# A change to a kernel

A Trainium2 kernel in Tile for eight cores. Each change is traced through the code before it is run; then its result is given, and at the end why.

## The kernel

This version passes the check below.

~~~python
import numpy as np
import ml_dtypes
import concourse.bass as bass
from concourse import mybir
from concourse.libnrt import get_dma_mask_from_physical, logical_to_physical_core_id, PhysicalAddress
BF = mybir.dt.bfloat16
F32 = mybir.dt.float32
ALU = mybir.AluOpType
ACTF = mybir.ActivationFunctionType
AX = mybir.AxisListType
NT = 16
H = 16
CHUNKS = [(0, 512), (512, 768), (768, 1024)]
def input_shard_spec():
    return {"L0_attn_x": (("core_a", "core_b"), None, None)}
def _tables():
    bf = ml_dtypes.bfloat16
    ident = np.eye(128, dtype=np.float32)
    J = np.zeros((128, 128), np.float32)
    for s in range(4):
        for d in range(16):
            for a in range(2):
                J[32 * s + 16 * a + d, 32 * s + d] = 1.0
                J[32 * s + 16 * a + d, 32 * s + 16 + d] = 1.0
    const = np.concatenate([ident, J], axis=1).astype(bf)
    inv = 1.0 / 10000.0 ** (np.arange(0, 16, 2, dtype=np.float32) / 16)
    rope = np.zeros((2, 128, 2048), np.float32)
    mask = np.zeros((2, 128, 64), np.float32)
    for p in range(2):
        pos = np.zeros(2048)
        for j in range(NT):
            i = 64 * j + np.arange(64)
            pos[128 * j:128 * j + 64] = 2 * i + p
            pos[128 * j + 64:128 * j + 128] = 2 * i + 1 - p
        ang = pos[None, :].astype(np.float32) * np.repeat(inv, 2)[:, None]
        for s in range(4):
            rope[p, 32 * s:32 * s + 16] = np.cos(ang)
            rope[p, 32 * s + 16:32 * s + 32] = np.sin(ang)
        c = np.arange(64)[None, :]
        r = np.arange(64)[:, None]
        mask[p, :64] = r <= c
        mask[p, 64:] = (r <= c) if p == 1 else (r < c)
    sel = np.zeros((8, 8, 128), np.float32)
    for e in range(8):
        sel[e, e] = 1.0
    return const, rope.astype(bf), mask.astype(bf), sel.astype(bf)
def kernel(tc, ins, outs):
    nc = tc.nc
    const_np, rope_np, mask_np, sel_np = _tables()
    const_d = nc.inline_tensor(const_np, name="const_tab")
    rope_d = nc.inline_tensor(rope_np, name="rope_tab")
    mask_d = nc.inline_tensor(mask_np, name="mask_tab")
    sel_d = nc.inline_tensor(sel_np.reshape(8, 1024), name="sel_tab")
    x = ins["L0_attn_x"]
    out = outs[0]
    sb = tc.sbuf_pool(name="sb", bufs=1)
    wk_pool = tc.sbuf_pool(name="wk", bufs=2)
    p_pool = tc.sbuf_pool(name="pp", bufs=5)
    ps_s = tc.psum_pool(name="ps_s", bufs=3)
    ps_acc = tc.psum_pool(name="ps_acc", bufs=1)
    ps_m = tc.psum_pool(name="ps_m", bufs=1)
    with sb as sb, wk_pool as wk, p_pool as pp, ps_s as ps_s, ps_acc as ps_acc, ps_m as ps_m:
        _body(tc, nc, ins, out, x, const_d, rope_d, mask_d, sel_d, sb, wk, pp, ps_s, ps_acc, ps_m)
def _body(tc, nc, ins, out, x, const_d, rope_d, mask_d, sel_d, sb, wk, pp, ps_s, ps_acc, ps_m):
    V, A, G, T, S = nc.vector, nc.scalar, nc.gpsimd, nc.tensor, nc.sync
    const = sb.tile([128, 256], BF, name="const")
    ident = const[:, 0:128]
    Jm = const[:, 128:256]
    rope = sb.tile([128, 2048], BF, name="rope")
    mask = sb.tile([128, 64], BF, name="mask")
    sel = sb.tile([8, 1024], BF, name="sel")
    xt = sb.tile([128, NT, 256], BF, name="xt")
    xh = sb.tile([128, NT, 256], BF, name="xh")
    XT = sb.tile([128, 2, 2048], BF, name="XT")
    KT = [sb.tile([128, 2048], BF, name=f"KT{g}") for g in range(4)]
    QT = [sb.tile([128, 1024], BF, name=f"QT{g}") for g in range(4)]
    VP = sb.tile([128, NT, H, 32], BF, name="VP")
    xres = sb.tile([128, 8, 256], BF, name="xres")
    bo_b = sb.tile([128, 256], BF, name="bo_b")
    wq = sb.tile([128, 2, 256], BF, name="wq")
    wkk = sb.tile([128, 2, 256], BF, name="wkk")
    wv = sb.tile([128, 2, 256], BF, name="wv")
    wo = sb.tile([128, 2, 256], BF, name="wo")
    WqT = sb.tile([128, 2, 4, 4, 32], BF, name="WqT")
    WkT = sb.tile([128, 2, 4, 4, 32], BF, name="WkT")
    WvT = sb.tile([128, 2, 256], BF, name="WvT")
    WoT = sb.tile([128, 2, 256], BF, name="WoT")
    w1 = sb.tile([128, 2, 8, 128], BF, name="w1")
    w2 = sb.tile([128, 8, 256], BF, name="w2")
    b1r = sb.tile([8, 128], BF, name="b1r")
    b1 = sb.tile([128, 8], F32, name="b1")
    b2 = sb.tile([8, 256], BF, name="b2")
    rc = sb.tile([8, 2, 256], BF, name="rc")
    WRT = sb.tile([128, 2, 2, 8], BF, name="WRT")
    stat = sb.tile([128, NT, 6], F32, name="stat")
    mv = sb.tile([128, NT, 2], F32, name="mv")
    vp1 = sb.tile([128, NT], F32, name="vp1")
    rstd = sb.tile([128, NT], F32, name="rstd")
    expm = sb.tile([128, 16], F32, name="expm")
    mine = sb.tile([128, 8, 256], BF, name="mine")
    land = sb.tile([128, 8, 8, 256], BF, name="land")
    res1 = sb.tile([128, 8, 256], F32, name="res1")
    gT = sb.tile([8, 1024], BF, name="gT")
    hiT = sb.tile([128, 2, 1024], BF, name="hiT")
    OTS = {q0: [sb.tile([128, q1 - q0], BF, name=f"OT{q0}_{g}") for g in range(4)] for q0, q1 in CHUNKS}
    hs = sb.tile([128, 8, 1024], BF, name="hs")
    p_sp = S.partition_id() % 2
    xv = x[0].rearrange("(j i two) d -> two i j d", two=2, i=64)
    for m in range(4):
        js = slice(4 * m, 4 * m + 4)
        S.dma_start(out=xt[0:64, js, :], in_=xv[bass.ds(p_sp, 1), :, js, :])
        S.dma_start(out=xt[64:128, js, :], in_=xv[bass.ds(1 - p_sp, 1), :, js, :])
        if m == 0:
            S.dma_start(out=rope[:, 0:1024], in_=rope_d[bass.ds(p_sp, 1), :, 0:1024])
        if m == 1:
            S.dma_start(out=mask[:], in_=mask_d[bass.ds(p_sp, 1), :, :])
            S.dma_start(out=rope[:, 1024:2048], in_=rope_d[bass.ds(p_sp, 1), :, 1024:2048])
    xr = x[0].rearrange("(t i two) d -> two i t d", two=2, i=128)
    S.dma_start(out=xres[:], in_=xr[bass.ds(p_sp, 1), :, :, :])
    A.dma_start(out=const[:], in_=const_d[:, :])
    A.dma_start(out=wkk[:], in_=ins["L0_attn_Wk"].rearrange("(h o) i -> o h i", h=2))
    A.dma_start(out=wq[:], in_=ins["L0_attn_Wq"].rearrange("(h o) i -> o h i", h=2))
    A.dma_start(out=wv[:], in_=ins["L0_attn_Wv"].rearrange("(h o) i -> o h i", h=2))
    G.dma_start(out=wo[:], in_=ins["L0_attn_Wo"].rearrange("(h o) i -> o h i", h=2))
    for kf in range(2):
        G.dma_start(out=w1[:, kf], in_=ins["L0_ffn_w1"].rearrange("e (k i) h -> k i e h", k=2)[kf])
    G.dma_start(out=w2[:], in_=ins["L0_ffn_w2"].rearrange("e h d -> h e d"))
    G.dma_start(out=sel[:], in_=sel_d[:, :])
    G.dma_start(out=b1r[:], in_=ins["L0_ffn_b1"][:, :])
    G.dma_start(out=b2[:], in_=ins["L0_ffn_b2"][:, :])
    G.dma_start(out=rc[:, 0, :], in_=ins["L0_ffn_w_route"][:, :])
    G.dma_start(out=rc[:, 1, :], in_=ins["L0_ffn_centroids"][:, :])
    G.dma_start(out=bo_b[:], in_=ins["L0_attn_bo"][None, :].broadcast_to([128, 256]))
    ebase = sb.tile([128, 1], F32, name="ebase")
    G.memset(ebase[:], float(np.e))
    G.memset(expm[:, 0:8], -0.5)
    G.memset(expm[:, 8:16], 0.5)
    G.memset(VP[:, :, :, 16:32], 0.0)
    G.memset(land[:].bitcast(F32), 0.0)
    G.memset(VP[:, :, :, 16:17], 1.0)
    half = [ps_m.tile([128, 2, 256], F32, name="m")]
    turn = [0]
    def mtile(shape, dt=F32):
        ap = half[0][0:shape[0], turn[0], :]
        turn[0] ^= 1
        if dt == BF:
            ap = ap.bitcast(BF)
        n = int(np.prod(shape[1:]))
        ap = ap[:, 0:n]
        if len(shape) == 3:
            return ap.rearrange("p (a b) -> p a b", a=shape[1])
        if len(shape) == 4:
            return ap.rearrange("p (a b c) -> p a b c", a=shape[1], b=shape[2])
        return ap
    def stile(shape, dt=F32):
        return ps_s.tile(shape, dt, name="s", tag="s")
    def prep_qk(w, WT, big):
        pt = big([128, 2, 256], BF)
        for kf in range(2):
            for oh in range(2):
                T.transpose(pt[:, kf, 128 * oh:128 * oh + 128], w[:, oh, 128 * kf:128 * kf + 128], ident)
        src = pt[:].rearrange("p k (h d) -> p (k h) d", d=16)
        dst = WT[:].rearrange("p k g s c -> p (k g s) c")
        A.copy(dst[:, :, 0:16], src)
        A.mul(dst[:, :, 16:32:2], src[:, :, 1:16:2], -1.0)
        A.copy(dst[:, :, 17:32:2], src[:, :, 0:16:2])
    def prep_plain(w, WT, big):
        pt = big([128, 2, 256], BF)
        for kf in range(2):
            for oh in range(2):
                T.transpose(pt[:, kf, 128 * oh:128 * oh + 128], w[:, oh, 128 * kf:128 * kf + 128], ident)
        V.tensor_copy(WT[:], pt[:])
    def ln_stats(m):
        js = slice(4 * m, 4 * m + 4)
        for j in range(4 * m, 4 * m + 4):
            V.bn_stats(stat[:, j, :], xt[:, j, :])
            V.bn_aggr(mv[:, j, :], stat[:, j, :])
        V.tensor_scalar_add(vp1[:, js], mv[:, js, 1], 1e-5)
        G.tensor_tensor(rstd[:, js], vp1[:, js], expm[:, 0:4], ALU.pow)
    def ln_norm(m):
        for j in range(4 * m, 4 * m + 4):
            V.tensor_scalar(xh[:, j, :], xt[:, j, :], mv[:, j, 0:1], rstd[:, j:j + 1], ALU.subtract, ALU.mult)
    def ln_T(m, h, big, eng):
        pt = big([128, 2, 2, 128], BF)
        for jj in range(2):
            for kf in range(2):
                T.transpose(pt[:, kf, jj, :], xh[:, 4 * m + 2 * h + jj, 128 * kf:128 * kf + 128], ident)
        c0 = 512 * m + 256 * h
        evac(eng, XT[:, :, c0:c0 + 256], pt[:].rearrange("p k j t -> p k (j t)"))
    def evac(eng, dst, src):
        if eng == "a":
            A.copy(dst, src)
        else:
            V.tensor_copy(dst, src)
    def k_proj(g, c0, w, big):
        cs = slice(c0, c0 + w)
        ps = big([128, w])
        for kf in range(2):
            T.matmul(ps[:], WkT[:, kf, g].rearrange("p s c -> p (s c)"), XT[:, kf, cs], start=kf == 0, stop=kf == 1)
        V.tensor_tensor(KT[g][:, cs], ps[:], rope[:, cs], ALU.mult)
    def q_proj(g, c0, w, big, eng):
        js = slice(c0 // 64, (c0 + w) // 64)
        ps = big([128, w])
        xo = XT[:].rearrange("p k (j t) -> p k j t", t=128)
        for kf in range(2):
            T.matmul(ps[:], WqT[:, kf, g].rearrange("p s c -> p (s c)"), xo[:, kf, js, 0:64], start=kf == 0, stop=kf == 1)
        km = wk.tile([128, w], BF, name="qm", tag=f"qm{w}")
        ro = rope[:].rearrange("p (j t) -> p j t", t=128)[:, js, 0:64]
        V.tensor_tensor(km[:].rearrange("p (j t) -> p j t", t=64), ps[:].rearrange("p (j t) -> p j t", t=64), ro, ALU.mult)
        yield
        ps2 = big([128, w])
        T.matmul(ps2[:], Jm, km[:], start=True, stop=True)
        evac(eng, QT[g][:, c0:c0 + w], ps2[:])
    def v_proj(j, big):
        ps = big([128, 256])
        for kf in range(2):
            T.matmul(ps[:], XT[:, kf, 128 * j:128 * j + 128], WvT[:, kf, :], start=kf == 0, stop=kf == 1)
        V.tensor_copy(VP[:, j, :, 0:16], ps[:].rearrange("p (h d) -> p h d", d=16))
    def run(gen):
        for _ in gen:
            pass
    def bank_units(q0, q1):
        pieces = []
        for j in range(q1 // 64):
            qs = max(q0, 64 * j)
            pieces.append((j, qs, q1 - qs))
        units, used = [], []
        for pc in pieces:
            for i, u in enumerate(units):
                if used[i] + pc[2] <= 512:
                    u.append((pc, used[i]))
                    used[i] += pc[2]
                    break
            else:
                units.append([(pc, 0)])
                used.append(pc[2])
        return list(zip(units, used))
    acc_cur = {}
    def emit_S(q):
        (q0, q1), g, unit, used = q["chunk"], q["g"], q["unit"], q["used"]
        for j, qs, w in [u[0] for u in unit]:
            ensure(f"K{g}_{j // 4}")
        for m in range(q0 // 256, q1 // 256):
            ensure(f"Q{g}_{m}")
        tiles = [stile([128, 2, 512]) for _ in range(2)]
        for (j, qs, w), off in unit:
            for s in range(4):
                T.matmul(tiles[s // 2][:, s % 2, off:off + w], KT[g][32 * s:32 * s + 32, 128 * j:128 * j + 128],
                         QT[g][32 * s:32 * s + 32, qs:qs + w], start=True, stop=True)
        P = pp.tile([128, 4, 512], BF, name="P")
        q["P"] = P
        for t in range(2):
            A.activation(P[:, 2 * t:2 * t + 2, 0:used], tiles[t][:, :, 0:used], ACTF.Exp, scale=1.0 / 16.0)
        for (j, qs, w), off in unit:
            if 64 * j >= q0:
                G.tensor_tensor(P[:, :, off:off + 64], P[:, :, off:off + 64],
                                mask[:].unsqueeze(1).broadcast_to([128, 4, 64]), ALU.mult)
    def emit_PV(q):
        (q0, q1), g, unit = q["chunk"], q["g"], q["unit"]
        for j, qs, w in [u[0] for u in unit]:
            ensure(f"V{j // 4}")
        if q["first"]:
            acc_cur["t"] = ps_acc.tile([128, 512], F32, name="acc")
        acc = acc_cur["t"]
        n = len(unit)
        for i, ((j, qs, w), off) in enumerate(unit):
            for s in range(4):
                T.matmul(acc[32 * s:32 * s + 32, qs - q0:qs - q0 + w], VP[:, j, 4 * g + s, :],
                         q["P"][:, s, off:off + w], start=q["first"] and i == 0,
                         stop=q["last"] and i == n - 1)
        if q["last"]:
            V.tensor_copy(OTS[q0][g][:, 0:q1 - q0], acc[:, 0:q1 - q0])
            if g == 3:
                done.add(f"O{q0}")
    def tok_tail(t, o, big, OT):
        pt = big([128, 4, 128], BF)
        for g in range(4):
            T.transpose(pt[:, g, :], OT[g][:, o:o + 128], ident)
        pv = pt[:].rearrange("p g (s c) -> p (g s) c", c=32)
        rec = wk.tile([128, 16, 1], F32, name="rec")
        V.reciprocal(rec[:], pv[:, :, 16:17])
        an = wk.tile([128, 16, 16], BF, name="an")
        V.tensor_tensor(an[:], pv[:, :, 0:16], rec[:].broadcast_to([128, 16, 16]), ALU.mult)
        yield
        pt2 = big([128, 2, 128], BF)
        anf = an[:].rearrange("p h d -> p (h d)")
        for kf in range(2):
            T.transpose(pt2[:, kf, :], anf[:, 128 * kf:128 * kf + 128], ident)
        aT = wk.tile([128, 2, 128], BF, name="aT")
        V.tensor_copy(aT[:], pt2[:])
        yield
        po = big([128, 256])
        for kf in range(2):
            T.matmul(po[:], aT[:, kf, :], WoT[:, kf, :], start=kf == 0, stop=kf == 1)
        x1 = res1[:, t, :]
        V.tensor_tensor(x1, po[:], x1, ALU.add)
        st2 = wk.tile([128, 6], F32, name="st2")
        mv2 = wk.tile([128, 2], F32, name="mv2")
        V.bn_stats(st2[:], x1)
        V.bn_aggr(mv2[:], st2[:])
        pin = wk.tile([128, 2], F32, name="pin")
        V.tensor_scalar_add(pin[:, 0:1], mv2[:, 1:2], 1e-5)
        V.tensor_scalar_max(pin[:, 1:2], mv2[:, 1:2], 0.0)
        pw = wk.tile([128, 2], F32, name="pw")
        G.tensor_tensor(pw[:], pin[:], expm[:, 7:9], ALU.pow)
        yield
        xh32 = wk.tile([128, 256], F32, name="xh32")
        V.tensor_scalar(xh32[:], x1, mv2[:, 0:1], pw[:, 0:1], ALU.subtract, ALU.mult)
        hl = wk.tile([128, 2, 256], BF, name="hl")
        G.tensor_copy(hl[:, 0, :], xh32[:])
        G.tensor_tensor(hl[:, 1, :], xh32[:], hl[:, 0, :], ALU.subtract)
        ninv = wk.tile([128, 1], F32, name="ninv")
        V.tensor_scalar(ninv[:], pw[:, 0:1], pw[:, 1:2], 16.0, ALU.mult, ALU.mult)
        V.tensor_scalar_max(ninv[:], ninv[:], 1e-12)
        V.reciprocal(ninv[:], ninv[:])
        yield
        pt3 = big([128, 2, 2, 128], BF)
        for hl_i in range(2):
            for kf in range(2):
                T.transpose(pt3[:, hl_i, kf, :], hl[:, hl_i, 128 * kf:128 * kf + 128], ident)
        loT = wk.tile([128, 2, 128], BF, name="loT")
        V.tensor_copy(hiT[:, :, 128 * t:128 * t + 128], pt3[:, 0])
        V.tensor_copy(loT[:], pt3[:, 1])
        yield
        pr = big([128, 16])
        for i in range(4):
            lt = hiT[:, i % 2, 128 * t:128 * t + 128] if i < 2 else loT[:, i % 2, :]
            T.matmul(pr[:], lt, WRT[:, i % 2].rearrange("p a e -> p (a e)"), start=i == 0, stop=i == 3)
        prs = wk.tile([128, 16], F32, name="prs")
        V.tensor_copy(prs[:], pr[:])
        lg = wk.tile([128, 8], F32, name="lg")
        V.scalar_tensor_tensor(lg[:], prs[:, 8:16], ninv[:], prs[:, 0:8], ALU.mult, ALU.add)
        mx = wk.tile([128, 8], F32, name="mx")
        V.max(mx[:], lg[:])
        dl = wk.tile([128, 1], F32, name="dl")
        V.tensor_tensor(dl[:], mx[:, 1:2], mx[:, 0:1], ALU.subtract)
        ed = wk.tile([128, 1], F32, name="ed")
        G.tensor_tensor(ed[:], ebase[:], dl[:], ALU.pow)
        yield
        ge = wk.tile([128, 2, 8], F32, name="ge")
        om = wk.tile([128, 1], F32, name="om")
        V.tensor_scalar(om[:], ed[:], -1.0, 1.0, ALU.mult, ALU.add)
        V.tensor_scalar(ge[:, 0, :], lg[:], mx[:, 0:1], om[:], ALU.is_ge, ALU.mult)
        V.tensor_scalar(ge[:, 1, :], lg[:], mx[:, 1:2], ed[:], ALU.is_ge, ALU.mult)
        V.tensor_tensor(ge[:, 0, :], ge[:, 0, :], ge[:, 1, :], ALU.add)
        sm = wk.tile([128, 1], F32, name="sm")
        V.tensor_reduce(sm[:], ge[:, 0, :], AX.X, ALU.add)
        V.reciprocal(sm[:], sm[:])
        gb = wk.tile([128, 8], BF, name="gb")
        V.tensor_scalar(gb[:], ge[:, 0, :], sm[:], None, ALU.mult)
        pg = big([8, 128], BF)
        T.transpose(pg[:], gb[:], ident)
        V.tensor_copy(gT[:, 128 * t:128 * t + 128], pg[:])
        yield
    def ffn_up(c0, w, big):
        for e in range(8):
            ph = big([128, 1024])
            for b0 in range(0, w, 512):
                n = min(512, w - b0)
                for kf in range(2):
                    T.matmul(ph[:, b0:b0 + n], w1[:, kf, e, :], hiT[:, kf, c0 + b0:c0 + b0 + n], start=kf == 0, stop=kf == 1)
            A.activation(hs[:, e, c0:c0 + w], ph[:, 0:w], ACTF.Gelu, bias=b1[:, e:e + 1])
    def gate_mul(e, c0, w, big):
        cs = slice(c0, c0 + w)
        pgb = big([128, w])
        T.matmul(pgb[:], sel[:, 128 * e:128 * e + 128], gT[:, cs], start=True, stop=True)
        V.tensor_tensor(hs[:, e, cs], hs[:, e, cs], pgb[:], ALU.mult)
    def ffn_down(t, big):
        ts = slice(128 * t, 128 * t + 128)
        po = big([128, 256])
        for e in range(8):
            T.matmul(po[:], hs[:, e, ts], w2[:, e, :], start=e == 0, stop=False)
        T.matmul(po[:], gT[:, ts], b2[:, :], start=False, stop=True)
        V.tensor_tensor(mine[:, t, :], po[:], res1[:, t, :], ALU.add)
        yield
    done = set()
    tasks = []
    def add(name, gen, deps=()):
        tasks.append((name, gen, deps))
    def step_task(tk):
        try:
            next(tk[1])
        except StopIteration:
            tasks.remove(tk)
            done.add(tk[0])
    def bg_step(n, skip=0):
        ready = [tk for tk in tasks if all(d in done for d in tk[2])]
        for tk in ready[skip:skip + n]:
            step_task(tk)
    def ensure(name):
        while name not in done:
            tk = [t for t in tasks if t[0] == name]
            if not tk:
                raise RuntimeError(name)
            for d in tk[0][2]:
                ensure(d)
            step_task(tk[0])
    def seq(*fns):
        for f in fns:
            r = f()
            if r is not None:
                yield from r
            yield
    def ln_task(m):
        for j in range(4 * m, 4 * m + 4):
            V.bn_stats(stat[:, j, :], xt[:, j, :])
            V.bn_aggr(mv[:, j, :], stat[:, j, :])
            if j % 2:
                yield
        js = slice(4 * m, 4 * m + 4)
        V.tensor_scalar_add(vp1[:, js], mv[:, js, 1], 1e-5)
        G.tensor_tensor(rstd[:, js], vp1[:, js], expm[:, 0:4], ALU.pow)
        yield
        ln_norm(m)
        yield
        ln_T(m, 0, mtile, "v")
        yield
        ln_T(m, 1, mtile, "v")
        yield
    def k_task(g, m):
        for h in range(2):
            k_proj(g, 512 * m + 256 * h, 256, mtile)
            yield
    def q_task(g, m):
        yield from q_proj(g, 256 * m, 256, mtile, "v")
        yield
    def v_task(m):
        for j in range(4 * m, 4 * m + 4):
            v_proj(j, mtile)
            yield
    def prep_task():
        for t in range(0, 8, 2):
            G.tensor_tensor(res1[:, t:t + 2, :], xres[:, t:t + 2, :], bo_b[:].unsqueeze(1).broadcast_to([128, 2, 256]), ALU.add)
        prep_plain(wo, WoT, mtile)
        yield
        pb = mtile([128, 8], BF)
        T.transpose(pb[:], b1r[:], ident[0:8, 0:8])
        V.tensor_copy(b1[:], pb[:])
        yield
        sq = wk.tile([8, 256], F32, name="sq")
        V.tensor_tensor(sq[:], rc[:, 1, :], rc[:, 1, :], ALU.mult)
        ss = wk.tile([8, 1], F32, name="ss")
        V.tensor_reduce(ss[:], sq[:], AX.X, ALU.add)
        G.tensor_tensor(ss[:], ss[:], expm[0:8, 8:9], ALU.pow)
        V.tensor_scalar_max(ss[:], ss[:], 1e-12)
        V.reciprocal(ss[:], ss[:])
        V.tensor_scalar(rc[:, 1, :], rc[:, 1, :], ss[:], None, ALU.mult)
        yield
        pw_ = mtile([128, 2, 2, 8], BF)
        for kf in range(2):
            for a in range(2):
                T.transpose(pw_[:, kf, a, :], rc[:, a, 128 * kf:128 * kf + 128], ident[0:8, 0:8])
        V.tensor_copy(WRT[:], pw_[:])
        yield
    def tail_task(q0, t, big):
        yield from tok_tail(t, 128 * t - q0, big, OTS[q0])
    def gate_task(e, c0, w):
        for b0 in range(c0, c0 + w, 256):
            gate_mul(e, b0, 256, mtile)
            yield
    def down_task(t):
        yield from ffn_down(t, mtile)
        yield
    quads = []
    for ch in CHUNKS:
        us = bank_units(*ch)
        for g in range(4):
            for i, (u, used) in enumerate(us):
                quads.append(dict(chunk=ch, g=g, unit=u, used=used, first=i == 0, last=i == len(us) - 1))
    with tc.manual_schedule():
        for m in range(2):
            ln_stats(m)
        prep_qk(wkk, WkT, stile)
        prep_qk(wq, WqT, stile)
        prep_plain(wv, WvT, stile)
        for m in range(2):
            ln_norm(m)
            for h in range(2):
                ln_T(m, h, stile, "a")
        done.update(["L0", "L1", "K0_0", "K0_1", "Q0_0", "Q0_1"])
        k_proj(0, 0, 512, stile)
        qg = q_proj(0, 0, 512, stile, "a")
        next(qg)
        k_proj(0, 512, 512, stile)
        run(qg)
        add("V0", v_task(0))
        for g in range(1, 4):
            for m in range(2):
                add(f"Q{g}_{m}", q_task(g, m))
                add(f"K{g}_{m}", k_task(g, m))
                if g == 1 and m == 0:
                    add("V1", v_task(1))
        add("L2", ln_task(2))
        add("prep", prep_task())
        for m in (2, 3):
            if m == 3:
                add("L3", ln_task(3), ["L2"])
            add(f"V{m}", v_task(m), [f"L{m}"])
            for g in range(4):
                add(f"K{g}_{m}", k_task(g, m), [f"L{m}"])
                add(f"Q{g}_{m}", q_task(g, m), [f"L{m}"])
        for q0, q1 in CHUNKS[:-1]:
            for t in range(q0 // 128, q1 // 128):
                add(f"T{t}", tail_task(q0, t, mtile), [f"O{q0}", "prep"])
        for e in range(8):
            add(f"G{e}", gate_task(e, 0, 768), ["UP"])
        for t in range(6):
            add(f"D{t}", down_task(t), [f"G{e}" for e in range(8)])
        pend = []
        for q in quads:
            if "UP" not in done and all(f"T{t}" in done for t in range(6)):
                ffn_up(0, 768, stile)
                done.add("UP")
            emit_S(q)
            bg_step(2)
            if len(pend) == 2:
                emit_PV(pend.pop(0))
            bg_step(1)
            pend.append(q)
        for q in pend:
            emit_PV(q)
        for t in (6, 7):
            add(f"T{t}", tail_task(768, t, stile), ["O768", "prep"])
        ensure("T6")
        ensure("T7")
        if "UP" not in done:
            for t in range(6):
                ensure(f"T{t}")
            ffn_up(0, 768, stile)
            done.add("UP")
        ffn_up(768, 256, stile)
        while tasks:
            bg_step(2)
        for e in range(8):
            gate_mul(e, 768, 256, stile)
        for t in (6, 7):
            run(ffn_down(t, stile))
    with tc.collective(replica_groups=[list(range(8))], shared_outs=[land[:]], sems=1) as cc:
        for arm in tc.SwitchCoreId([mybir.EngineType.Pool]):
            r = arm.logical % 8
            base = arm.logical - r
            phys0 = logical_to_physical_core_id(base, arm.node_id_4)
            dst = PhysicalAddress.from_phys(phys0, node_id=arm.node_id_4)
            cc.remote_dma(land[:, r], mine[:], remote_sem=cc.sems[0], pid=dst.pnc, routing_id=dst.rid,
                          dma_engine_mask=get_dma_mask_from_physical(int(arm) % 128, phys0))
            if r == 0:
                n = 0
                for k in range(8):
                    ph = logical_to_physical_core_id(base + k, arm.node_id_4)
                    n += bin(get_dma_mask_from_physical(ph, phys0)).count("1")
                cc.wait_inc(cc.sems[0], n, acquire=[land[:]])
    for r in range(8):
        ov = out[r // 2].rearrange("(t i two) d -> two i t d", i=128, two=2)[r % 2]
        eng = S if r % 2 else A
        eng.dma_start(out=ov, in_=land[:, r])
~~~

## The check

Each version is built for the chip and then run in the instruction-level simulator with its race detector on. The run must end, and the outputs must be finite and agree with the reference within bounds. A version can fail by a data race, a semaphore race, a deadlock, NaN or inf, wrong values, a read of memory that it has not written, or a refusal by the build. The simulator fills memory that was never written with NaN and refuses most reads of bytes that still belong to an earlier tile. Tile gives a tile its slot at its first write; tiles of one tag take their slots in the order in which the code first writes them, while other ready work may be reordered; a deadlock over slots is found when the kernel is built. The race detector takes semaphore waits and drains, with what follows from them, as order. Queue order serves between TensorE's matmuls and transposes, except in the row-tile case below; on another engine it does not order a compute instruction's write after an earlier compute instruction's read, whatever the distance. It also counts as data races, when nothing orders them, two engines on one PSUM bank and 32-partition quadrant, reads included; two matmuls from different row tiles of one tiling mode into one bank and quadrant; and two Pool instructions in which different Q7 cores both read or both write the same 16 partitions, the cores being counted from each operand's start partition. A wait on an engine's compute instruction covers its earlier compute instructions. Most reads of SBUF or PSUM bytes last written under another tensor's name are refused, padding included.

## Change 1, to the kernel above

~~~diff
--- before.py
+++ after.py
@@ -104,40 +104,42 @@
     hiT = sb.tile([128, 2, 1024], BF, name="hiT")
     OTS = {q0: [sb.tile([128, q1 - q0], BF, name=f"OT{q0}_{g}") for g in range(4)] for q0, q1 in CHUNKS}
     hs = sb.tile([128, 8, 1024], BF, name="hs")
+    A.dma_start(out=const[:], in_=const_d[:, :])
+    A.dma_start(out=wkk[:], in_=ins["L0_attn_Wk"].rearrange("(h o) i -> o h i", h=2))
+    A.dma_start(out=wq[:], in_=ins["L0_attn_Wq"].rearrange("(h o) i -> o h i", h=2))
     p_sp = S.partition_id() % 2
     xv = x[0].rearrange("(j i two) d -> two i j d", two=2, i=64)
-    for m in range(4):
+    xr = x[0].rearrange("(t i two) d -> two i t d", two=2, i=128)
+    def load_x(m):
         js = slice(4 * m, 4 * m + 4)
         S.dma_start(out=xt[0:64, js, :], in_=xv[bass.ds(p_sp, 1), :, js, :])
         S.dma_start(out=xt[64:128, js, :], in_=xv[bass.ds(1 - p_sp, 1), :, js, :])
-        if m == 0:
-            S.dma_start(out=rope[:, 0:1024], in_=rope_d[bass.ds(p_sp, 1), :, 0:1024])
-        if m == 1:
-            S.dma_start(out=mask[:], in_=mask_d[bass.ds(p_sp, 1), :, :])
-            S.dma_start(out=rope[:, 1024:2048], in_=rope_d[bass.ds(p_sp, 1), :, 1024:2048])
-    xr = x[0].rearrange("(t i two) d -> two i t d", two=2, i=128)
+    load_x(0)
+    S.dma_start(out=rope[:, 0:512], in_=rope_d[bass.ds(p_sp, 1), :, 0:512])
+    load_x(1)
+    S.dma_start(out=rope[:, 512:1024], in_=rope_d[bass.ds(p_sp, 1), :, 512:1024])
+    S.dma_start(out=wv[:], in_=ins["L0_attn_Wv"].rearrange("(h o) i -> o h i", h=2))
+    S.dma_start(out=mask[:], in_=mask_d[bass.ds(p_sp, 1), :, :])
+    load_x(2)
+    S.dma_start(out=rope[:, 1024:2048], in_=rope_d[bass.ds(p_sp, 1), :, 1024:2048])
+    load_x(3)
     S.dma_start(out=xres[:], in_=xr[bass.ds(p_sp, 1), :, :, :])
-    A.dma_start(out=const[:], in_=const_d[:, :])
-    A.dma_start(out=wkk[:], in_=ins["L0_attn_Wk"].rearrange("(h o) i -> o h i", h=2))
-    A.dma_start(out=wq[:], in_=ins["L0_attn_Wq"].rearrange("(h o) i -> o h i", h=2))
-    A.dma_start(out=wv[:], in_=ins["L0_attn_Wv"].rearrange("(h o) i -> o h i", h=2))
-    G.dma_start(out=wo[:], in_=ins["L0_attn_Wo"].rearrange("(h o) i -> o h i", h=2))
+    S.dma_start(out=wo[:], in_=ins["L0_attn_Wo"].rearrange("(h o) i -> o h i", h=2))
     for kf in range(2):
-        G.dma_start(out=w1[:, kf], in_=ins["L0_ffn_w1"].rearrange("e (k i) h -> k i e h", k=2)[kf])
-    G.dma_start(out=w2[:], in_=ins["L0_ffn_w2"].rearrange("e h d -> h e d"))
-    G.dma_start(out=sel[:], in_=sel_d[:, :])
-    G.dma_start(out=b1r[:], in_=ins["L0_ffn_b1"][:, :])
-    G.dma_start(out=b2[:], in_=ins["L0_ffn_b2"][:, :])
-    G.dma_start(out=rc[:, 0, :], in_=ins["L0_ffn_w_route"][:, :])
-    G.dma_start(out=rc[:, 1, :], in_=ins["L0_ffn_centroids"][:, :])
-    G.dma_start(out=bo_b[:], in_=ins["L0_attn_bo"][None, :].broadcast_to([128, 256]))
+        S.dma_start(out=w1[:, kf], in_=ins["L0_ffn_w1"].rearrange("e (k i) h -> k i e h", k=2)[kf])
+    S.dma_start(out=w2[:], in_=ins["L0_ffn_w2"].rearrange("e h d -> h e d"))
+    S.dma_start(out=bo_b[:], in_=ins["L0_attn_bo"][None, :].broadcast_to([128, 256]))
+    S.dma_start(out=sel[:], in_=sel_d[:, :])
+    S.dma_start(out=b1r[:], in_=ins["L0_ffn_b1"][:, :])
+    S.dma_start(out=b2[:], in_=ins["L0_ffn_b2"][:, :])
+    S.dma_start(out=rc[:, 0, :], in_=ins["L0_ffn_w_route"][:, :])
+    S.dma_start(out=rc[:, 1, :], in_=ins["L0_ffn_centroids"][:, :])
     ebase = sb.tile([128, 1], F32, name="ebase")
     G.memset(ebase[:], float(np.e))
     G.memset(expm[:, 0:8], -0.5)
     G.memset(expm[:, 8:16], 0.5)
-    G.memset(VP[:, :, :, 16:32], 0.0)
-    G.memset(land[:].bitcast(F32), 0.0)
-    G.memset(VP[:, :, :, 16:17], 1.0)
+    dumi = sb.tile([128, 1], F32, name="dumi")
+    A.activation(dumi[:], expm[:, 0:1], ACTF.Exp)
     half = [ps_m.tile([128, 2, 256], F32, name="m")]
     turn = [0]
     def mtile(shape, dt=F32):
@@ -251,8 +253,10 @@
         q["P"] = P
         for t in range(2):
             A.activation(P[:, 2 * t:2 * t + 2, 0:used], tiles[t][:, :, 0:used], ACTF.Exp, scale=1.0 / 16.0)
-        for (j, qs, w), off in unit:
-            if 64 * j >= q0:
+    def emit_mask(q):
+        P = q["P"]
+        for (j, qs, w), off in q["unit"]:
+            if 64 * j >= q["chunk"][0]:
                 G.tensor_tensor(P[:, :, off:off + 64], P[:, :, off:off + 64],
                                 mask[:].unsqueeze(1).broadcast_to([128, 4, 64]), ALU.mult)
     def emit_PV(q):
@@ -303,7 +307,7 @@
         V.tensor_scalar_max(pin[:, 1:2], mv2[:, 1:2], 0.0)
         pw = wk.tile([128, 2], F32, name="pw")
         G.tensor_tensor(pw[:], pin[:], expm[:, 7:9], ALU.pow)
-        yield
+        yield 3
         xh32 = wk.tile([128, 256], F32, name="xh32")
         V.tensor_scalar(xh32[:], x1, mv2[:, 0:1], pw[:, 0:1], ALU.subtract, ALU.mult)
         hl = wk.tile([128, 2, 256], BF, name="hl")
@@ -313,7 +317,7 @@
         V.tensor_scalar(ninv[:], pw[:, 0:1], pw[:, 1:2], 16.0, ALU.mult, ALU.mult)
         V.tensor_scalar_max(ninv[:], ninv[:], 1e-12)
         V.reciprocal(ninv[:], ninv[:])
-        yield
+        yield 3
         pt3 = big([128, 2, 2, 128], BF)
         for hl_i in range(2):
             for kf in range(2):
@@ -336,7 +340,7 @@
         V.tensor_tensor(dl[:], mx[:, 1:2], mx[:, 0:1], ALU.subtract)
         ed = wk.tile([128, 1], F32, name="ed")
         G.tensor_tensor(ed[:], ebase[:], dl[:], ALU.pow)
-        yield
+        yield 3
         ge = wk.tile([128, 2, 8], F32, name="ge")
         om = wk.tile([128, 1], F32, name="om")
         V.tensor_scalar(om[:], ed[:], -1.0, 1.0, ALU.mult, ALU.add)
@@ -377,16 +381,19 @@
     tasks = []
     def add(name, gen, deps=()):
         tasks.append((name, gen, deps))
+    clock = [0]
+    hold = {}
     def step_task(tk):
         try:
-            next(tk[1])
+            hold[tk[0]] = clock[0] + (next(tk[1]) or 1)
         except StopIteration:
             tasks.remove(tk)
             done.add(tk[0])
-    def bg_step(n, skip=0):
-        ready = [tk for tk in tasks if all(d in done for d in tk[2])]
-        for tk in ready[skip:skip + n]:
-            step_task(tk)
+    def bg_step(n):
+        for tk in list(tasks):
+            if n and all(d in done for d in tk[2]) and hold.get(tk[0], 0) <= clock[0]:
+                step_task(tk)
+                n -= 1
     def ensure(name):
         while name not in done:
             tk = [t for t in tasks if t[0] == name]
@@ -410,7 +417,7 @@
         js = slice(4 * m, 4 * m + 4)
         V.tensor_scalar_add(vp1[:, js], mv[:, js, 1], 1e-5)
         G.tensor_tensor(rstd[:, js], vp1[:, js], expm[:, 0:4], ALU.pow)
-        yield
+        yield 3
         ln_norm(m)
         yield
         ln_T(m, 0, mtile, "v")
@@ -428,9 +435,18 @@
         for j in range(4 * m, 4 * m + 4):
             v_proj(j, mtile)
             yield
+    def vset_task():
+        for m in range(1, 4):
+            G.memset(VP[:, 4 * m:4 * m + 4, :, 16:32], 0.0)
+            G.memset(VP[:, 4 * m:4 * m + 4, :, 16:17], 1.0)
+            yield
+        for r in range(8):
+            G.memset(land[:, r].bitcast(F32), 0.0)
+            yield 2
     def prep_task():
-        for t in range(0, 8, 2):
-            G.tensor_tensor(res1[:, t:t + 2, :], xres[:, t:t + 2, :], bo_b[:].unsqueeze(1).broadcast_to([128, 2, 256]), ALU.add)
+        for t in range(8):
+            G.tensor_tensor(res1[:, t, :], xres[:, t, :], bo_b[:], ALU.add)
+            yield
         prep_plain(wo, WoT, mtile)
         yield
         pb = mtile([128, 8], BF)
@@ -442,6 +458,7 @@
         ss = wk.tile([8, 1], F32, name="ss")
         V.tensor_reduce(ss[:], sq[:], AX.X, ALU.add)
         G.tensor_tensor(ss[:], ss[:], expm[0:8, 8:9], ALU.pow)
+        yield 3
         V.tensor_scalar_max(ss[:], ss[:], 1e-12)
         V.reciprocal(ss[:], ss[:])
         V.tensor_scalar(rc[:, 1, :], rc[:, 1, :], ss[:], None, ALU.mult)
@@ -470,9 +487,10 @@
     with tc.manual_schedule():
         for m in range(2):
             ln_stats(m)
+        G.memset(VP[:, 0:4, :, 16:32], 0.0)
+        G.memset(VP[:, 0:4, :, 16:17], 1.0)
         prep_qk(wkk, WkT, stile)
         prep_qk(wq, WqT, stile)
-        prep_plain(wv, WvT, stile)
         for m in range(2):
             ln_norm(m)
             for h in range(2):
@@ -481,8 +499,10 @@
         k_proj(0, 0, 512, stile)
         qg = q_proj(0, 0, 512, stile, "a")
         next(qg)
+        prep_plain(wv, WvT, stile)
         k_proj(0, 512, 512, stile)
         run(qg)
+        add("VS", vset_task())
         add("V0", v_task(0))
         for g in range(1, 4):
             for m in range(2):
@@ -506,19 +526,23 @@
             add(f"G{e}", gate_task(e, 0, 768), ["UP"])
         for t in range(6):
             add(f"D{t}", down_task(t), [f"G{e}" for e in range(8)])
-        pend = []
-        for q in quads:
+        n = len(quads)
+        for i, q in enumerate(quads):
+            clock[0] += 1
             if "UP" not in done and all(f"T{t}" in done for t in range(6)):
                 ffn_up(0, 768, stile)
                 done.add("UP")
             emit_S(q)
+            if i >= 2:
+                emit_mask(quads[i - 2])
             bg_step(2)
-            if len(pend) == 2:
-                emit_PV(pend.pop(0))
+            if i >= 3:
+                emit_PV(quads[i - 3])
             bg_step(1)
-            pend.append(q)
-        for q in pend:
-            emit_PV(q)
+        for i in (n - 2, n - 1):
+            emit_mask(quads[i])
+        for i in (n - 3, n - 2, n - 1):
+            emit_PV(quads[i])
         for t in (6, 7):
             add(f"T{t}", tail_task(768, t, stile), ["O768", "prep"])
         ensure("T6")
@@ -530,6 +554,7 @@
             done.add("UP")
         ffn_up(768, 256, stile)
         while tasks:
+            clock[0] += 1
             bg_step(2)
         for e in range(8):
             gate_mul(e, 768, 256, stile)
~~~

### Trace

**Step 1. Hunks in diff order.**
- DMA hunk: the loads of `const`, `wkk` and `wq` move earlier on the ACT queue. `wv`, `wo`, `w1`, `w2`, `bo_b`, `sel`, `b1r`, `b2` and `rc` move to SP. `rope` is loaded in three pieces.
- The memsets of `VP` and `land` leave the preamble. A tile `dumi` and one Exp into it are added.
- `emit_S` loses the mask multiply, which becomes `emit_mask(q)` on `P`.
- `tok_tail` gets three `yield 3`. `ln_task` and `prep_task` get one each.
- `step_task` and `bg_step` use `clock` and `hold`.
- `vset_task` ("VS") memsets `VP` for m = 1..3 and then `land`. `prep_task` does `res1` in 8 steps.
- Main sequence: `VP` m = 0 memset, later `prep_plain(wv…)`, masks two quads late, PV three quads late, and clock ticks.

**Step 2. DMA hunk.** Does every tile keep a writer before its first read? `rope` columns 0:512, 512:1024 and 1024:2048 cover 2048, and every other tile still has one load. A cast may not go on SP. `sel` is bf16 from `_tables()`. `wkk`, `wq`, `wv` and `xt` were already loaded by HWDGE into bf16 tiles. The dtypes of the FFN inputs are not printed, so nothing is concluded from them. The broadcast repeats only a source, which the Trainium skill's DMA page permits.

**Step 3. `dumi`.** It reads `expm[:, 0:1]`, which `G.memset(expm[:, 0:8], -0.5)` writes first. Nothing reads `dumi`. The value is exp(-0.5), which is finite.

**Step 4. `VP` and `land` memsets.** Can a PV matmul be written before the ones and zeros of its block? VS is first in `tasks`. Trip i=0 (clock 1) steps m=1, i=1 steps m=2, i=2 steps m=3. The first `emit_PV(quads[i - 3])` is at i=3 and reads j ≤ 7, so m ≤ 1. Blocks 2 and 3 are only read from the second chunk on. `land[:, r]` is stepped every second clock from clock 4, eight times, well before the collective. This closes at `if i >= 3:`.

**Step 5. Masks and `pp`.** P(i) is written at trip i, masked at i+2 and read at i+3. In trip i, mask(i-2) is written before PV(i-3), whose own mask was written at i-1. At the end, masks n-2 and n-1 precede the last three PVs. Slot reuse: P(i) takes the slot of P(i-5), whose PV was written at trip i-2. Five slots suffice.

**Step 6. How many tasks now run interleaved?** Before, `ready[skip:skip + n]` gave `bg_step(2)` the first two ready tasks and `bg_step(1)` the first one, so at most two tasks were mid-way, apart from those `ensure` finishes. Now each step sets `hold[tk[0]] = clock[0] + (next(tk[1]) or 1)`. `bg_step(1)` runs in the same clock as `bg_step(2)`, so the first two tasks are held and a third one is stepped. Where a step yields 3, still later tasks are taken for two more clocks. Does any tile live across a yield in a pool of two slots?

**Step 7. Live ranges in `tok_tail`.** `wk` has `bufs=2`, and every T task uses the same tags. Numbering the segments:
- `an`: written in 1, read in 2.
- `aT`: written in 2, read in 3.
- `mv2`, `pw`: written in 3, read in 4, with `yield 3` between.
- `hl`: written in 4, read in 5, with `yield 3` between.
- `ninv`: written in 4, read in 6 by `V.scalar_tensor_tensor(lg[:], prs[:, 8:16], ninv[:], …)`.
- `lg`, `mx`, `ed`: written in 6, read in 7, with `yield 3` between.

So three T tasks at the same stage need three slots where two exist.

**Step 8. Do three T tasks really overlap?** Chunk 0 packs into 5 units, so 20 quads. Chunk 1 has 6 units, 24 quads, and chunk 2 has 8 units, 32 quads. n = 76. O0 is done at `emit_PV(quads[19])`, trip i=22, and T0..T3 are then ready once `prep` is.

Steps ahead of them, with the final StopIteration counted: VS 12, V0 5, Q/K of g 1..3 36, V1 5, L2 7, prep 14, m=2 29, L3 7, m=3 29. That is 144, while the loop offers about 228. T tasks are therefore reached well inside the loop, unless a fault stops the trace sooner. They are also reached while L3 gates the m=3 tasks.

**Step 9. Run T0, T1, T2.** If all three start at clock c, segment 1 of T2 writes `an` before segment 2 of T0 has been written. T2's VectorE write of `an` needs the slot that T0's PE transposes of `anf` release. Those transposes go to the other half of `half[0]`, one PSUM bank, and under the bank tracking they come after T2's read of `pt` in that same VectorE instruction. Each awaits the other.

If T0 and T1 start at c and T2 later:
- T2 at c+1 or c+2: T0 and T1 run segment 3 at c+2 and are held until c+5. T2 runs segment 3 at c+3 or c+4 and writes a third `mv2`. The write is `V.bn_aggr(mv2[:], st2[:])`. The reader that frees T0's slot is T0's `V.tensor_scalar(xh32[:], …)`, later on the same in-order VectorE queue. That cannot proceed.
- T2 at c+3, taken because T0 and T1 are held: segment 3 at c+5 comes after T0's segment 4, so `mv2` passes. T0's segment 4 at c+5 is held to c+8. At c+8 the order is T0 segment 5, T1 segment 5, T2 segment 4. T2 writes a third `ninv`, and T0's reader of it is in segment 6 at c+9, later on VectorE. That blocks again.

A start at c+4 or later would need earlier tasks to fill all three picks at c+3, while T0 and T1 themselves sit in hold. With L3 alone ahead there are two free picks, and with nothing ahead three. T3 offers the same collision.

**Step 10. Does `manual_schedule` save it?** The code order is fixed within it, and tiles of one tag get slots in the order written. The third first-write precedes the releasing read in that order on one engine. Nothing printed moves the read ahead. The cycle is found when the kernel is built.

**Step 11. Other tasks, briefly.** `qm256` lives across one yield in `q_proj`. The queue alternates Q and K, so three neighbouring tasks hold at most two Qs; `ensure` could add another, with the same kind of failure. `sq` and `ss` belong to `prep` alone. mtile halves are evacuated within the segment that fills them.

**Step 12. Weighing.** Loads, memsets, masks and P slots hold. The new stepping runs three or more tail tasks against tiles of two slots, and the third first-write waits for a read written later on VectorE. No data is compared before this is met. The forecast is a slot deadlock at build time.

Verdict before the run: it deadlocks (chance of passing: 5 in 100).

### Result

The version deadlocked.

~~~text
concourse.bass_interp.DeadlockException: Deadlock detected!
Tile mv2_1310 (needed by I-1312, InstBNStatsAggregate from kernel.py::304) is waiting for a slot of tag 'mv2' (without tag= or offset=, a tile's tag is its name) of pool 'wk' (bufs=2); all of that tag's slots are held by mv2_1260, mv2_1272.
If the tiles on a line above must be live at the same time, raise bufs= for their tag or give some of them another tag.
Core 0, ins I-1314, InstTensorScalarPtr from kernel.py::306 deadlocked waiting for instruction I-1312, InstBNStatsAggregate from kernel.py::304 to complete in instruction I-1314
Core 0, ins I-1315, InstTensorScalarPtr from kernel.py::307 deadlocked waiting for instruction I-1312, InstBNStatsAggregate from kernel.py::304 to complete in instruction I-1315
Core 0, ins I-1315, InstTensorScalarPtr from kernel.py::307 deadlocked waiting for instruction I-1314, InstTensorScalarPtr from kernel.py::306 to start in instruction I-1315
Core 0, ins I-1317, InstTensorTensor from kernel.py::309 deadlocked waiting for instruction I-1314, InstTensorScalarPtr from kernel.py::306 to complete in instruction I-1317
Core 0, ins I-1317, InstTensorTensor from kernel.py::309 deadlocked waiting for instruction I-1315, InstTensorScalarPtr from kernel.py::307 to complete in instruction I-1317
Core 0, ins I-1332, InstReciprocal from kernel.py::285 deadlocked waiting for instruction I-1315, InstTensorScalarPtr from kernel.py::307 to start in instruction I-1332
Core 0, ins I-1334, InstTensorTensor from kernel.py::287 deadlocked waiting for instruction I-1332, InstReciprocal from kernel.py::285 to complete in instruction I-1334
Core 0, ins I-1352, InstMatmult from kernel.py::189 deadlocked waiting for instruction I-1332, InstReciprocal from kernel.py::285 to complete in instruction I-1352
Core 0, ins I-1352, InstMatmult from kernel.py::189 deadlocked waiting for instruction I-1334, InstTensorTensor from kernel.py::287 to complete in instruction I-1352
[cut]
~~~

## Trying a fix

Step 9 found this in its c+1 or c+2 case: mv2_1310 is the third tail's tile, I-1312 its `V.bn_aggr(mv2[:], st2[:])`, and mv2_1260 and mv2_1272 fill bufs=2. Letting each tail wait for the tail two before it leaves two in flight, T6 and T7 included.

~~~diff
--- before.py
+++ after.py
@@ -522,5 +522,5 @@
         for q0, q1 in CHUNKS[:-1]:
             for t in range(q0 // 128, q1 // 128):
-                add(f"T{t}", tail_task(q0, t, mtile), [f"O{q0}", "prep"])
+                add(f"T{t}", tail_task(q0, t, mtile), [f"O{q0}", "prep"] + ([f"T{t - 2}"] if t > 1 else []))
         for e in range(8):
             add(f"G{e}", gate_task(e, 0, 768), ["UP"])
@@ -545,5 +545,5 @@
             emit_PV(quads[i])
         for t in (6, 7):
-            add(f"T{t}", tail_task(768, t, stile), ["O768", "prep"])
+            add(f"T{t}", tail_task(768, t, stile), ["O768", "prep", f"T{t - 2}"])
         ensure("T6")
         ensure("T7")
~~~

Even and odd tails form two chains with one live member each, so no wk tag needs a third slot; `ensure` follows the same dependencies. No SBUF is added. Tails stand behind the Q tasks in the list, so the Q order and its two `qm256` slots are undisturbed. UP may come after the loop, which the closing code handles. What remains is a fault hidden behind the deadlock, perhaps in the moved memsets or loads. Chance of passing: 86 in 100.

The patched version passed the check.

The pass confirms that the two dependency edits together remove the slot deadlock and that nothing behind it fails the check; neither edit was run alone, nor on a chip. The patch cures the fault. It gives up the start of a third tail while two are parked; the masks, loads and stepping of the change stay. A cap on unfinished tails in `bg_step`, with the dependency edit of T6 and T7 kept, would be another place, not run.

## Why change 1 failed

The deciding rule is that a tile takes its slot at its first write, tiles of one tag in written order; where `manual_schedule` fixes the code order on an engine, two slots cannot serve a third tile whose write comes before the read that frees one on that engine.

The passing kernel has the same tail tiles and live ranges, with plain `yield` where the change has `yield 3`. There `ready[skip:skip + n]` always took the earliest ready tasks, so `bg_step` started no third of T0 to T5 while two were unfinished.

On a chip. The build stops while the instructions are being ordered, so no program exists and nothing reaches a chip.

The trace in hindsight. The forecast was right, by the right cause. Steps 7 and 9 decided it: live ranges across yields, then a third `bn_aggr` ahead of the releasing read on VectorE. The `an` and `ninv` cases of step 9 are not run.

Recounted: 20 + 24 + 32 = 76 quads, and 144 steps ahead of the tails, both right.

Step 6 is false in "at most two tasks were mid-way": a task left half-done could be displaced by earlier ones becoming ready, as T0 by the m=3 tasks once L3 ends. What the fault needs still holds: among T0 to T5 at most two were mid-way.

Step 2 is false in "every other tile still has one load": `xt` has eight, `w1` and `rc` two each, which together cover their tiles, so its conclusion stands. It left the FFN dtypes open; the patched version keeps those SP loads as the change wrote them and passes, so the check accepts them.

To carry over. When a change to a task stepper lets parked tasks be passed over, count how many instances of one generator can be half-done together, and compare that with `bufs` for every tile written before a yield and read after it.
